# Vector-engine layer-norm stages regrouped, and the upper limit of the edge windows' start column changed

A Trainium2 kernel in raw Bass, reviewed for correctness before it was run.

## The reference

~~~python
import numpy as np
import jax
import jax.numpy as jnp
def _softmax(x, axis=-1):
    return jax.nn.softmax(x, axis=axis)
def _gelu(x):
    return jax.nn.gelu(x, approximate=True)
def _silu(x):
    return jax.nn.silu(x)
def _sigmoid(x):
    return jax.nn.sigmoid(x)
def _layernorm(x, axis=-1, eps=1e-05):
    m = jnp.mean(x, axis=axis, keepdims=True)
    v = jnp.var(x, axis=axis, keepdims=True)
    return (x - m) / jnp.sqrt(v + eps)
def _scatter_add(tgt, idx, src, axis=0):
    return tgt.at[idx].add(src)
def _segment_sum(src, seg, n):
    return jax.ops.segment_sum(src, seg, n)
kernel_name = 'mk_gnn_preln_d4_gnn_r32_779d95'
def setup_inputs(seed: int=0):
    np.random.seed(seed)
    _w = jnp.asarray
    def _rec_inputs():
        import jax
        import jax.numpy as jnp
        _gk = jax.random.key(seed)
        x = -0.0005121 + 1.001 * jax.random.normal(jax.random.fold_in(_gk, 1), (50000, 64), jnp.float32)
        src = jax.random.randint(jax.random.fold_in(_gk, 2), (50000,), 0, 50000, jnp.int32)
        dst = jnp.minimum((50000 * jax.random.uniform(jax.random.fold_in(_gk, 3), (50000,)) ** 2.0).astype(jnp.int32), 49999)
        _o = jnp.argsort(dst, stable=True)
        src = src[_o]
        dst = dst[_o]
        edge_attr_3 = 0.000669165 + 0.999965 * jax.random.normal(jax.random.fold_in(_gk, 12), (50000, 3), jnp.float32)
        return (x, src, dst, edge_attr_3)
    x, src, dst, edge_attr_3 = _rec_inputs()
    def _L0_gnn_setup():
        import jax, jax.numpy as jnp
        import numpy as np
        N = 50000
        E = 25000
        D_IN = 64
        D_OUT = 64
        key = jax.random.key(seed)
        k1, k2, k3 = jax.random.split(key, 3)
        x = jax.random.normal(k1, (N, D_IN), dtype=jnp.float32)
        edge_index = jax.random.randint(k2, (2, E), 0, N, dtype=jnp.int32)
        W = jax.random.normal(k3, (D_OUT, D_IN), dtype=jnp.float32) * 0.05
        b = jnp.zeros((D_OUT,), dtype=jnp.float32)
        prelu_a = jnp.full((1,), 0.25, dtype=jnp.float32)
        return {'x': x, 'edge_index': edge_index, 'W': W, 'b': b, 'prelu_a': prelu_a}
    _L0_gnn_all = _L0_gnn_setup()
    _L0_gnn_in = {k: v for k, v in _L0_gnn_all.items() if k in ('W', 'b', 'prelu_a')}
    del _L0_gnn_all
    def _L1_gnn_setup():
        import jax, jax.numpy as jnp
        import numpy as np
        N_NODES = 50000
        N_EDGES = 25000
        D_IN = 64
        D_OUT = 64
        key = jax.random.key(seed)
        k1, k2, k3 = jax.random.split(key, 3)
        x = jax.random.normal(k1, (N_NODES, D_IN), dtype=jnp.float32)
        edge_index = jax.random.randint(k2, (2, N_EDGES), 0, N_NODES, dtype=jnp.int64)
        limit = np.sqrt(6.0 / (D_IN + D_OUT)).astype(np.float32)
        weight = jax.random.uniform(k3, (D_IN, D_OUT), dtype=jnp.float32, minval=-limit, maxval=limit)
        bias = jnp.zeros((D_OUT,), dtype=jnp.float32)
        return {'x': x, 'edge_index': edge_index, 'weight': weight, 'bias': bias}
    _L1_gnn_all = _L1_gnn_setup()
    _L1_gnn_in = {k: v for k, v in _L1_gnn_all.items() if k in ('weight', 'bias')}
    del _L1_gnn_all
    def _L2_gnn_setup():
        import jax, jax.numpy as jnp
        import numpy as np
        N_NODES = 50000
        N_EDGES = 25000
        IN_NF = 64
        HID_NF = 64
        OUT_NF = 64
        def _linear_init(key, fan_in, fan_out):
            kw, kb = jax.random.split(key)
            bound = 1.0 / np.sqrt(fan_in)
            W = jax.random.uniform(kw, (fan_in, fan_out), jnp.float32, -bound, bound)
            b = jax.random.uniform(kb, (fan_out,), jnp.float32, -bound, bound)
            return (W, b)
        key = jax.random.key(seed)
        ks = jax.random.split(key, 9)
        h = jax.random.normal(ks[0], (N_NODES, IN_NF), jnp.float32)
        edges_index = jax.random.randint(ks[1], (2, N_EDGES), 0, N_NODES, jnp.int64)
        coord_diff = jax.random.normal(ks[2], (N_EDGES, 3), jnp.float32)
        We1, be1 = _linear_init(ks[3], 2 * IN_NF + 1, HID_NF)
        We2, be2 = _linear_init(ks[4], HID_NF, HID_NF)
        Wa, ba = _linear_init(ks[5], HID_NF, 1)
        Wn1, bn1 = _linear_init(ks[6], HID_NF + IN_NF, HID_NF)
        Wn2, bn2 = _linear_init(ks[7], HID_NF, OUT_NF)
        return {'h': h, 'edges_index': edges_index, 'coord_diff': coord_diff, 'We1': We1, 'be1': be1, 'We2': We2, 'be2': be2, 'Wa': Wa, 'ba': ba, 'Wn1': Wn1, 'bn1': bn1, 'Wn2': Wn2, 'bn2': bn2}
    _L2_gnn_all = _L2_gnn_setup()
    _L2_gnn_in = {k: v for k, v in _L2_gnn_all.items() if k in ('We1', 'be1', 'We2', 'be2', 'Wa', 'ba', 'Wn1', 'bn1', 'Wn2', 'bn2')}
    del _L2_gnn_all
    def _L3_gnn_setup():
        import jax, jax.numpy as jnp
        import numpy as np
        N_NODES = 3125
        N_EDGES = 31250
        D_IN = 64
        D_OUT = 64
        key = jax.random.key(seed)
        k_x, k_e, k_w, k_b = jax.random.split(key, 4)
        x = jax.random.normal(k_x, (N_NODES, D_IN), dtype=jnp.float32)
        edge_index = jax.random.randint(k_e, (2, N_EDGES), 0, N_NODES, dtype=jnp.int64)
        deg = jax.ops.segment_sum(jnp.ones((N_EDGES,), jnp.float32), edge_index[1], num_segments=N_NODES)
        node_degrees = jnp.maximum(deg, 1.0)
        W = jax.random.normal(k_w, (D_OUT, D_IN), dtype=jnp.float32) * (1.0 / np.sqrt(D_IN))
        b = jax.random.normal(k_b, (D_OUT,), dtype=jnp.float32) * 0.01
        return {'x': x, 'edge_index': edge_index, 'node_degrees': node_degrees, 'W': W, 'b': b}
    _L3_gnn_all = _L3_gnn_setup()
    _L3_gnn_in = {k: v for k, v in _L3_gnn_all.items() if k in ('W', 'b')}
    del _L3_gnn_all
    return {'x': x, 'src': src, 'dst': dst, 'edge_attr_3': edge_attr_3, 'L0_gnn_W': _L0_gnn_in['W'], 'L0_gnn_b': _L0_gnn_in['b'], 'L0_gnn_prelu_a': _L0_gnn_in['prelu_a'], 'L1_gnn_weight': _L1_gnn_in['weight'], 'L1_gnn_bias': _L1_gnn_in['bias'], 'L2_gnn_We1': _L2_gnn_in['We1'], 'L2_gnn_be1': _L2_gnn_in['be1'], 'L2_gnn_We2': _L2_gnn_in['We2'], 'L2_gnn_be2': _L2_gnn_in['be2'], 'L2_gnn_Wa': _L2_gnn_in['Wa'], 'L2_gnn_ba': _L2_gnn_in['ba'], 'L2_gnn_Wn1': _L2_gnn_in['Wn1'], 'L2_gnn_bn1': _L2_gnn_in['bn1'], 'L2_gnn_Wn2': _L2_gnn_in['Wn2'], 'L2_gnn_bn2': _L2_gnn_in['bn2'], 'L3_gnn_W': _L3_gnn_in['W'], 'L3_gnn_b': _L3_gnn_in['b']}
def reference(x, src, dst, edge_attr_3, L0_gnn_W, L0_gnn_b, L0_gnn_prelu_a, L1_gnn_weight, L1_gnn_bias, L2_gnn_We1, L2_gnn_be1, L2_gnn_We2, L2_gnn_be2, L2_gnn_Wa, L2_gnn_ba, L2_gnn_Wn1, L2_gnn_bn1, L2_gnn_Wn2, L2_gnn_bn2, L3_gnn_W, L3_gnn_b):
    import jax
    import jax.numpy as jnp
    def _L0_gnn_ref(x, edge_index, W, b, prelu_a):
        import jax, jax.numpy as jnp
        import numpy as np
        N = 50000
        E = 25000
        D_IN = 64
        D_OUT = 64
        n = x.shape[0]
        row, col = (edge_index[0], edge_index[1])
        loop = jnp.arange(n, dtype=edge_index.dtype)
        row = jnp.concatenate([row, loop])
        col = jnp.concatenate([col, loop])
        ones = jnp.ones(row.shape[0], dtype=x.dtype)
        deg = jax.ops.segment_sum(ones, col, num_segments=n)
        dinv = jnp.where(deg > 0, jax.lax.rsqrt(deg), 0.0)
        norm = dinv[row] * dinv[col]
        h = x @ W.T
        msg = h[row] * norm[:, None]
        out = jax.ops.segment_sum(msg, col, num_segments=n) + b
        return jnp.where(out >= 0, out, prelu_a * out)
    def _L1_gnn_ref(x, edge_index, weight, bias):
        import jax, jax.numpy as jnp
        import numpy as np
        N_NODES = 50000
        N_EDGES = 25000
        D_IN = 64
        D_OUT = 64
        n = x.shape[0]
        loops = jnp.arange(n, dtype=edge_index.dtype)
        row = jnp.concatenate([edge_index[0], loops])
        col = jnp.concatenate([edge_index[1], loops])
        deg = jax.ops.segment_sum(jnp.ones_like(row, dtype=x.dtype), row, num_segments=n)
        deg_inv_sqrt = jnp.where(deg > 0, jax.lax.rsqrt(deg), jnp.zeros_like(deg))
        norm = deg_inv_sqrt[row] * deg_inv_sqrt[col]
        h = x @ weight
        out = jax.ops.segment_sum(h[row] * norm[:, None], col, num_segments=n)
        return out + bias
    def _L2_gnn_ref(h, edges_index, coord_diff, We1, be1, We2, be2, Wa, ba, Wn1, bn1, Wn2, bn2):
        import jax, jax.numpy as jnp
        import numpy as np
        N_NODES = 50000
        N_EDGES = 25000
        IN_NF = 64
        HID_NF = 64
        OUT_NF = 64
        def _linear_init(key, fan_in, fan_out):
            kw, kb = jax.random.split(key)
            bound = 1.0 / np.sqrt(fan_in)
            W = jax.random.uniform(kw, (fan_in, fan_out), jnp.float32, -bound, bound)
            b = jax.random.uniform(kb, (fan_out,), jnp.float32, -bound, bound)
            return (W, b)
        row = edges_index[0]
        col = edges_index[1]
        radial = jnp.sum(coord_diff ** 2, axis=1, keepdims=True)
        edge_in = jnp.concatenate([h[row], h[col], radial], axis=1)
        e = jax.nn.silu(edge_in @ We1 + be1)
        e = jax.nn.silu(e @ We2 + be2)
        att = jax.nn.sigmoid(e @ Wa + ba)
        e = e * att
        agg = jax.ops.segment_sum(e, row, num_segments=h.shape[0])
        node_in = jnp.concatenate([h, agg], axis=1)
        out = jax.nn.silu(node_in @ Wn1 + bn1) @ Wn2 + bn2
        return out
    def _L3_gnn_ref(x, edge_index, node_degrees, W, b):
        import jax, jax.numpy as jnp
        import numpy as np
        N_NODES = 3125
        N_EDGES = 31250
        D_IN = 64
        D_OUT = 64
        src, dst = (edge_index[0], edge_index[1])
        agg = jax.ops.segment_sum(x[src], dst, num_segments=x.shape[0])
        mean = agg / node_degrees[:, None]
        return mean @ W.T + b
    edge_index = jnp.stack([src, dst])
    deg = jnp.maximum(jax.ops.segment_sum(jnp.ones(dst.shape, jnp.float32), dst, num_segments=50000), 1.0)
    h = jnp.maximum(_layernorm(x, axis=-1), 0.0)
    x = x + _L0_gnn_ref(h, edge_index, L0_gnn_W, L0_gnn_b, L0_gnn_prelu_a)
    h = jnp.maximum(_layernorm(x, axis=-1), 0.0)
    x = x + _L1_gnn_ref(h, edge_index, L1_gnn_weight, L1_gnn_bias)
    h = jnp.maximum(_layernorm(x, axis=-1), 0.0)
    x = x + _L2_gnn_ref(h, edge_index, edge_attr_3, L2_gnn_We1, L2_gnn_be1, L2_gnn_We2, L2_gnn_be2, L2_gnn_Wa, L2_gnn_ba, L2_gnn_Wn1, L2_gnn_bn1, L2_gnn_Wn2, L2_gnn_bn2)
    h = jnp.maximum(_layernorm(x, axis=-1), 0.0)
    x = x + _L3_gnn_ref(h, edge_index, deg, L3_gnn_W, L3_gnn_b)
    return x
_drawn_inputs = setup_inputs
def setup_inputs(seed=0):
    import zlib
    import numpy as np
    out = dict(_drawn_inputs(seed))
    spreads = {'L0_gnn_b': (0.0, 0.1), 'L1_gnn_bias': (0.0, 0.1)}
    factors = {'edge_attr_3': 8.0,
     'L2_gnn_We1': 8.0,
     'L2_gnn_be1': 26.549,
     'L2_gnn_We2': 8.0,
     'L2_gnn_be2': 25.112,
     'L2_gnn_Wa': 8.0,
     'L2_gnn_bn1': 4.45,
     'L3_gnn_b': 6.66}
    for name, (base, spread) in spreads.items():
        noise = np.random.default_rng([zlib.crc32(name.encode()), seed]).standard_normal(out[name].shape)
        drawn = base * np.exp(spread * noise) if base else spread * noise
        out[name] = jnp.asarray(drawn.astype(out[name].dtype))
    for name, factor in factors.items():
        out[name] = (out[name] * factor).astype(out[name].dtype)
    return out
~~~

## The kernel before

This version passed the check below.

Parts that the change does not touch are left out, as marked.

~~~python
from contextlib import ExitStack
import concourse.bass as bass
from concourse import mybir
F32 = mybir.dt.float32
F16 = mybir.dt.float16
BF16 = mybir.dt.bfloat16
I32 = mybir.dt.int32
ALU = mybir.AluOpType
ACT = mybir.ActivationFunctionType
AX = mybir.AxisListType
P = 128
N = 50000
E = 50000
D = 64
C = 392
NODE_TILES = N // P
NODE_REST = N - NODE_TILES * P
EDGE_TILES = E // P
EDGE_REST = E - EDGE_TILES * P
ROWS = P * C
DUMP = ROWS
EPS = 1e-5
PAIRS = C // 2
RING = 7
CHUNK = 14
CHUNKS = C // CHUNK
CW = CHUNK * D
NRING = 4
ZW = CW // 2
WIN = 4
WP = WIN * P
WD = WIN * D
GROUPS = 4
GP = C // GROUPS
D3 = 3 * D
W2 = 2 * D
SHIFT = P.bit_length() - 1
L0, L1, L2, L3 = range(4)
def wait(eng, sem, value):
    if not (isinstance(value, int) and value <= 0):
        eng.wait_ge(sem, value)
def pipeline(eng, steps, ring, stages):
    most = max(lag for lag, _ in stages)
    peeled = max(1, -(-most // ring))
# ... lines 45 to 52 left out
    for s in range(most):
        for lag, stage in stages:
            if s < lag:
                stage(steps + s - lag, (s - lag) % ring, steps // ring + (s - lag) // ring)
def linker(eng, sem, before):
    count = [before]
    def link(ins):
# ... lines 60 to 63 left out
def gnn_kernel(nc, x, src, dst, edge_attr, W0, b0, prelu_a, W1, b1, We1, be1, We2, be2, Wa, ba,
               Wn1, bn1, Wn2, bn2, W3, b3, out):
    xs = nc.dram_tensor("x_scratch", [P, C * D], F32, kind="Internal").ap()
    table = [nc.dram_tensor(f"table{l}", [ROWS, D if l == L2 else D3], F32 if l == L2 else BF16,
                            kind="Internal").ap() for l in range(4)]
    acc = [nc.dram_tensor(f"acc{k}", [ROWS + P, D], F32, kind="Internal").ap() for k in range(2)]
    acc_s = nc.dram_tensor("acc_stragglers", [ROWS + P, D], F32, kind="Internal").ap()
    def by_partition(t):
        return t[0:ROWS, :].rearrange("(p t) d -> p (t d)", p=P)
    with ExitStack() as ctx:
        def sb(name, shape, dt=F32):
            return ctx.enter_context(nc.sbuf_tensor(name, shape, dt))
        def sem(name):
            return ctx.enter_context(nc.semaphore(name))
# ... lines 78 to 104 left out
        ARENA = 20 * CW + 8 * CHUNK
# ... lines 106 to 154 left out
        psum = ctx.enter_context(nc.psum_tensor("psum", [P, 8, 512], F32))
# ... lines 156 to 166 left out
        p_nT = [flat[:, 2048 * 0 + 1024 * k:1024 * k + CW] for k in range(2)]
        p_nO = [flat[:, 2048 + 1024 * k:2048 + 1024 * k + CW] for k in range(2)]
        x_copied, edges_loaded, weights_loaded = sem("x_copied"), sem("edges_loaded"), sem("weights_loaded")
        pad_clear, iota_done, setup_step, degree_rooted = (sem(n) for n in
# ... lines 171 to 175 left out
        f_ready, f_gathered, f_spread, f_step, f_equal, f_summed, f_message, f_added, f_back, pool_through = (
            sem(n) for n in ("f_ready", "f_gathered", "f_spread", "f_step", "f_equal", "f_summed", "f_message",
                             "f_added", "f_back", "pool_through"))
        high_kept, rest_made, middle_kept, low_made = (
            sem(n) for n in ("high_kept", "rest_made", "middle_kept", "low_made"))
        inverted = sem("inverted")
        x_in = [sem(f"x_in{k}") for k in range(NRING)]
        x_stored = [sem(f"x_stored{k}") for k in range(NRING)]
        scaled, agg_clear = sem("scaled"), sem("agg_clear")
        flipped, flip_copied = sem("flipped"), sem("flip_copied")
        squares = sem("attr_squares")
        meta_ready, onehot, counted = sem("meta_ready"), sem("onehot"), sem("counted")
        ranked, distance, target_made = sem("ranked"), sem("distance"), sem("target_made")
        rows_ready = sem("rows_ready")
        gathered = [sem(f"gathered{s}") for s in range(RING)]
        key_spread, equal, summed, msg_ready = (sem(n) for n in ("key_spread", "equal", "summed", "msg_ready"))
        added = [sem(f"added{k}") for k in range(2)]
        flipped_rows, rows_T, radial_term = sem("flipped_rows"), sem("rows_T"), sem("radial_term")
        mlp1, sig1, act1, mlp2, sig2, act2 = (sem(n) for n in ("mlp1", "sig1", "act1", "mlp2", "sig2", "act2"))
        natural, att_ready, weighted = sem("natural"), sem("att_ready"), sem("weighted")
        loaded = [sem(f"loaded{k}") for k in range(NRING)]
        agg_T, agg_T_kept, agg_out = sem("agg_T"), sem("agg_T_kept"), sem("agg_out")
        z_out, z_sig, z_ready = sem("z_out"), sem("z_sig"), sem("z_ready")
        rectified, x_new = sem("rectified"), sem("x_new")
        rstd_inverted, factor_ready = sem("rstd_inverted"), sem("factor_ready")
        x_part, x_sum, var_sum, mean_ready = (sem(n) for n in
                                                         ("x_part", "x_sum", "var_sum", "mean_ready"))
        centred, squared, var_ready, rstd_ready, h_ready = (sem(n) for n in
                                                            ("centred", "squared", "var_ready", "rstd_ready", "h_ready"))
        stored = [sem(f"stored{k}") for k in range(NRING)]
        out_stored = sem("out_stored")
        HALF = CHUNKS // NRING
        TOTAL = 16 * HALF
        counts_plus, hist_closed = sem("counts_plus"), sem("hist_closed")
        wait_over, wait_over_v, wait_over_s = sem("wait_over"), sem("wait_over_v"), sem("wait_over_s")
        meta_built, weights_clear = sem("meta_built"), sem("weights_clear")
        x_by_tile = x[0:NODE_TILES * P, :].rearrange("(t p) d -> p t d", p=P)
        out_by_tile = out[0:NODE_TILES * P, :].rearrange("(t p) d -> p t d", p=P)
        xs_by_tile = xs.rearrange("p (t d) -> p t d", d=D)
        def pair(t, j):
            return t[:, j * W2:(j + 1) * W2]
        def cols(c):
            return bass.ds(c * CHUNK, CHUNK)
        def spread(t, n):
            return t.unsqueeze(2).to_broadcast([P, n, D])
        def grid(t, n=CHUNK):
            return t.rearrange("p (t d) -> p t d", d=D) if len(t.shape) == 2 else t
        def agg_of(c):
            return agg[:, bass.ds(c * CW, CW)]
        SPLIT = {0: 0, 1: 1, 3: 2}
        def parts_of(n, slot, k):
            return (n_p3 if n == 3 else n_p)[slot % 2].rearrange("p (t d) -> p t d", d=D3)[:, :, k * D:(k + 1) * D]
        def last_use(q, slot):
            return q if slot == 0 else q - 1
        KEYED = {L0: 0, L1: 1, L3: 2}
        tables_in = [1, 1, 2, 1]
        gathers_before = [16 * 2 * (PAIRS // RING) * sum(tables_in[:l]) for l in range(4)]
        Z_PARTS = C * D // ZW
        ZEROED = 16 * 2 * (Z_PARTS + 1)
        X_PARTS = 13
        X_COPIES = 16 * (X_PARTS + 3)
        EDGE_LOADS = 16 * 3 * 3
        WEIGHT_LOADS = 16 * (2 * len(mats) + 2 + 1 + 8 + 1 + 6 + 2)
        STRAGGLER_ADDS = C + 2
        block = ctx.enter_context(nc.Block())
        @block.sync
        def _(sp):
            in_groups = (GROUPS - 1) * GP
            for tile, a, w in ((s_key[0], dst, 1), (s_key[1], src, 1), (s_attr, edge_attr, 3)):
                flat_ = a if w == 1 else a.rearrange("n d -> (n d)")
                T = P * w
# ... lines 247 to 254 left out
            for tile, a, w in ((s_key[0], dst, 1), (s_key[1], src, 1), (s_attr, edge_attr, 3)):
                flat_ = a if w == 1 else a.rearrange("n d -> (n d)")
                T = P * w
# ... lines 258 to 269 left out
            for n in range(5):
# ... lines 271 to 290 left out
                def load_x(c, slot, turn, n=n):
                    if not (isinstance(c, int) and c < NRING):
# ... lines 293 to 297 left out
                        sp.sem_inc(wait_over_s, 1)
                    sp.dma_start(n_x[slot], xs[:, bass.ds(c * CW, CW)]).then_inc(x_in[slot], 16)
                def store_x(c, slot, turn, n=n):
                    sp.wait_ge(x_new, (n - 1) * CHUNKS + c + 1)
                    sp.sem_inc(wait_over_s, 1)
                    if n < 4:
                        sp.dma_start(xs[:, bass.ds(c * CW, CW)], n_x[slot]).then_inc(x_stored[slot], 16)
                        return
                    last_chunk = isinstance(c, int) and c == CHUNKS - 1
                    count_ = NODE_TILES - c * CHUNK if last_chunk else CHUNK
                    sp.dma_start(out_by_tile[:, bass.ds(c * CHUNK, count_), :],
                                 grid(n_x[slot])[:, 0:count_, :]).then_inc(x_stored[slot], 16)
                    if last_chunk:
                        sp.dma_start(out[NODE_TILES * P:N, :],
                                     grid(n_x[slot])[0:NODE_REST, count_, :]).then_inc(out_stored, 16)
                def store_rows(c, slot, turn, n=n):
                    if n == 2:
# ... lines 315 to 330 left out
        def _(pool):
# ... lines 332 to 335 left out
            for n in range(5):
                def centre(c, slot, turn, n=n):
                    pool.wait_ge(mean_ready, n * CHUNKS + c + 1)
                    if not (isinstance(c, int) and c < NRING):
                        if n == 2:
# ... lines 341 to 353 left out
                def rstd(c, slot, turn):
                    pool.wait_ge(var_ready, 3 * CHUNKS + c + 1)
                    nc.gpsimd.tensor_tensor(n_v[slot], n_v[slot], expo[:, 0:1].to_broadcast([P, CHUNK]),
                                            ALU.pow).then_inc(rstd_ready, 1)
                if n < 4:
                    lag = 2 if n else 1
                    pipeline(pool, CHUNKS, NRING, ([(lag + 4, low), (lag + 3, rest_of)] if n in SPLIT else []) +
                             [(lag, centre)] + ([(lag + 1, rstd)] if n == 3 else []))
                if n < 4:
                    l = n
                    def gather(q, slot, turn, l=l):
                        pool.wait_ge(rows_ready, l * PAIRS + q + 1)
                        pool.sem_inc(wait_over, 1)
                        for k in range(tables_in[l]):
                            for j in range(2):
# ... lines 369 to 374 left out
                                ).then_inc(gathered[slot], 16)
                    def add(q, slot, turn):
                        pool.wait_ge(msg_ready, q + 1)
                        pool.wait_ge(target_made, q + 1)
                        for j in range(2):
                            wait(pool, added[j], 16 * q)
                            pool.sem_inc(wait_over, 1)
                            nc.gpsimd.indirect_dma_start(
                                out=acc[j][:, :],
                                out_offset=bass.IndirectOffsetOnAxis(ap=e_sct[slot][:, j:j + 1], axis=0),
                                in_=e_msg[slot][:, j * D:(j + 1) * D], in_offset=None,
                                compute_op=ALU.add).then_inc(added[j], 16)
                    if l == L2:
                        pool.wait_ge(zeroed, ZEROED)
# ... lines 389 to 395 left out
                    with pool.If(any_missed > 0):
# ... lines 397 to 399 left out
                        with pool.Fori(0, C) as a:
# ... lines 401 to 408 left out
                            nc.gpsimd.indirect_dma_start(
                                out=acc_s[:, :], out_offset=bass.IndirectOffsetOnAxis(ap=f_tgt[:, 0:1], axis=0),
                                in_=f_msg, in_offset=None, compute_op=ALU.add).then_inc(f_added, 16)
                        pool.wait_ge(f_added, 16 * STRAGGLER_ADDS * (w + 1))
                        pool.dma_start(agg[:, :], by_partition(acc_s)).then_inc(f_back, 16)
# ... lines 414 to 416 left out
        def _(act):
# ... lines 418 to 447 left out
            def degree_root(k):
                act.wait_ge(counts_plus, k + 1)
                nc.scalar.activation(root_, dinv[k][:, :], ACT.Sqrt).then_inc(degree_rooted, 1)
            degree_root(0)
            for n in range(5):
                def keep_T(c, slot, turn, n=n):
# ... lines 454 to 457 left out
                    else:
                        wait(act, agg_out, g - 1)
                    last = nc.scalar.copy(n_T[slot % 2], p_nT[0 if n == 3 else slot % 2])
                    if n == 3:
                        last = nc.scalar.copy(n_y[slot % 2], p_nT[1])
                    last.then_inc(agg_T_kept, 1)
                def rectify(c, slot, turn):
                    act.wait_ge(agg_out, c + 1)
                    wait(act, x_new, c - 1)
                    nc.scalar.activation(n_r[slot % 2], p_nO[slot % 2], ACT.Relu, scale=-1.0)
                    nc.scalar.activation(n_y[slot % 2], p_nO[slot % 2], ACT.Relu).then_inc(rectified, 1)
                def z_sigmoid(c, slot, turn):
                    act.wait_ge(z_out, c + 1)
                    wait(act, agg_out, 2 * CHUNKS + c - 1)
                    nc.scalar.activation(n_r[slot % 2], p_nO[0], ACT.Sigmoid, bias=bn1c[:, 0:1]).then_inc(z_sig, 1)
                def square(c, slot, turn, n=n):
                    act.wait_ge(centred, n * CHUNKS + c + 1)
                    wait(act, var_ready, n * CHUNKS + c)
                    nc.scalar.activation(n_s, n_q[slot], ACT.Square).then_inc(squared, 1)
                def root(c, slot, turn, n=n):
                    act.wait_ge(var_ready, n * CHUNKS + c + 1)
                    nc.scalar.activation(n_v[slot], n_v[slot], ACT.Sqrt).then_inc(rstd_ready, 1)
                def high(c, slot, turn, n=n):
                    act.wait_ge(h_ready, n * CHUNKS + c + 1)
# ... lines 482 to 485 left out
                def middle(c, slot, turn, n=n):
                    act.wait_ge(rest_made, SPLIT[n] * CHUNKS + c + 1)
                    nc.scalar.copy(parts_of(n, slot, 1), grid(n_q[slot])).then_inc(middle_kept, 1)
                lag = 2 if n else 1
                stages = [(1, keep_T)] if n == 3 else []
# ... lines 491 to 546 left out
                if l == L2:
                    pipeline(act, PAIRS, RING, [(0, rows), (2, keep_rows_T), (3, sigmoid2), (2, sigmoid1),
                                                (3, attention), (3, message)])
                elif l == L0:
                    pipeline(act, PAIRS, RING, [(0, rows), (0, index_load(1))])
                    degree_root(1)
# ... lines 553 to 555 left out
        def _(dve):
            tail = 96
            for t in s_key:
                nc.vector.memset(t[tail:GP, (GROUPS - 1) * P:], P * C - 1)
            nc.vector.memset(s_attr[tail:GP, (GROUPS - 1) * P * 3:], 0.0).then_inc(pad_clear, 1)
            for name in mats:
                nc.vector.memset(bd[name][:, :], 0.0)
            nc.vector.memset(ext[:, P:P + 2], 0.0).then_inc(weights_clear, 1)
            nc.vector.memset(ones[:, :], 1.0)
            nc.vector.memset(zero[:, :], 0.0).then_inc(zero_ready, 1)
            link = linker(dve, setup_step, 0)
            dve.wait_ge(iota_done, 1)
            link(nc.vector.tensor_copy(colf[:, :], tmpi[0][:, 0:P]))
            link(nc.vector.tensor_copy(col16[:, :], tmpi[0]))
            link(nc.vector.tensor_copy(pcol[:, :], e_int[0][:, 0:1]))
            link(nc.vector.tensor_copy(dumprow[:, :], e_int[0][:, 1:2]))
            nc.vector.tensor_scalar(ident, colf[:, :], pcol[:, 0:1], None, ALU.is_equal)
            nc.vector.tensor_scalar(tri[:, :], colf[:, :], pcol[:, 0:1], None, ALU.is_lt)
            dve.wait_ge(edges_loaded, EDGE_LOADS)
            nc.vector.tensor_copy(s_val[1][0:GP, :], s_key[1][0:GP, :])
            link(nc.vector.tensor_copy(s_val[0][0:GP, :], s_key[0][0:GP, :]))
            low, lowi, start = s_low[0:GP, :], s_lowi[0:GP, :], s_from[0:GP, :]
            link(nc.vector.tensor_reduce(low, s_val[0][0:GP, :].rearrange("p (k e) -> p k e", e=P), axis=AX.X,
                                         op=ALU.min))
            link(nc.vector.tensor_copy(lowi, low))
            link(nc.vector.tensor_scalar(lowi, lowi, SHIFT, None, ALU.arith_shift_right))
            link(nc.vector.tensor_copy(start, lowi))
            link(nc.vector.tensor_scalar(start, start, float(C - WIN), None, ALU.min))
            dve.wait_ge(squares, 1)
            nc.vector.tensor_reduce(s_val[2][0:GP, :], s_attr[0:GP, :].rearrange("p (t d) -> p t d", d=3),
                                    axis=AX.X, op=ALU.add).then_inc(staged, 1)
            dve.wait_ge(unrolled, 1)
            for k in range(2):
                row, dist, part_, col = (meta[k][:, :, j] for j in range(4))
                raw, bits = tmpi[0][:, 0:C], tmpi[1][:, 0:C]
                link(nc.vector.tensor_copy(raw, p_set[k]))
                link(nc.vector.tensor_scalar(bits, raw, P - 1, None, ALU.bitwise_and))
                link(nc.vector.tensor_copy(part_, bits))
                link(nc.vector.tensor_scalar(bits, raw, SHIFT, None, ALU.arith_shift_right))
                link(nc.vector.tensor_copy(col, bits))
                link(nc.vector.scalar_tensor_tensor(out=row, in0=part_, scalar=float(C), in1=col,
                                                    op0=ALU.mult, op1=ALU.add))
                link(nc.vector.tensor_copy(index[k][:, :], row))
                link(nc.vector.tensor_scalar(dist, row, dumprow[:, 0:1], None, ALU.subtract))
            link(nc.vector.tensor_tensor(krel[:, :], meta[0][:, :, 3], p_set[3], ALU.subtract))
            link(nc.vector.scalar_tensor_tensor(out=krel[:, :], in0=krel[:, :], scalar=float(P),
                                                in1=meta[0][:, :, 2], op0=ALU.mult, op1=ALU.add))
            link(nc.vector.scalar_tensor_tensor(out=missed[:, :], in0=krel[:, :], scalar=float(WP),
                                                in1=meta[0][:, :, 1], op0=ALU.is_ge, op1=ALU.mult))
            link(nc.vector.tensor_scalar(tmp, p_set[3], float(D), None, ALU.mult))
            link(nc.vector.tensor_copy(window[:, :], tmp))
            nc.vector.tensor_copy(radial[:, :], p_set[2]).then_inc(meta_built, 1)
            nc.vector.tensor_reduce(furthest, krel[:, :], axis=AX.X, op=ALU.max).then_inc(furthest_made, 1)
            dve.wait_ge(furthest_flipped, 1)
            link(nc.vector.tensor_reduce(furthest1[0:1, :], p_far, axis=AX.X, op=ALU.max))
            link(nc.vector.tensor_scalar(furthest1[0:1, :], furthest1[0:1, :], float(WP), None, ALU.is_ge))
            nc.vector.tensor_copy(flag[:, :], furthest1[0:1, :]).then_inc(flag_ready, 1)
            def one_hots(k):
                def stage(q, slot, turn):
# ... lines 615 to 618 left out
                    for j in range(2):
                        nc.vector.tensor_scalar(buf[:, j * P:(j + 1) * P], col16[:, 0:P],
                                                e_meta[slot][:, 4 * j + 2:4 * j + 3], None, ALU.is_equal)
                        last = nc.vector.tensor_scalar(buf[:, 2 * P + j * C:2 * P + (j + 1) * C], col16[:, 0:C],
                                                       e_meta[slot][:, 4 * j + 3:4 * j + 4], None, ALU.is_equal)
                    last.then_inc(onehot, 1)
                return stage
            def finalise(k):
                dve.wait_ge(hist_closed, k + 1)
                last = nc.vector.tensor_scalar(dinv[k][:, :], p_hist, 1.0, None, ALU.add)
                last.then_inc(counts_plus, 1)
                if k == 0:
                    link(nc.vector.tensor_scalar(rdeg[:, :], p_hist, 1.0, None, ALU.max))
                    link(nc.vector.reciprocal(rdeg[:, :], rdeg[:, :]))
            pipeline(dve, PAIRS, RING, [(0, one_hots(0))])
            finalise(0)
            dve.wait_ge(weights_loaded, WEIGHT_LOADS)
            for m, name in enumerate(("W0", "W3")):
                dve.wait_ge(flipped, 2)
                nc.vector.tensor_copy(bd[name][:, :], p_sum[m])
            nc.vector.tensor_scalar(nalpha[:, :], alpha[:, :], -1.0, None, ALU.mult).then_inc(flip_copied, 1)
            dve.wait_ge(flip_copied, 1)
            for n in range(5):
                def scale(c, slot, turn, n=n):
                    factor = {1: dinv[0], 2: dinv[1], 4: rdeg}[n]
                    wait(dve, agg_T, (n - 1) * CHUNKS + c - 1)
                    nc.vector.tensor_tensor(grid(n_a[0][slot % 2]), grid(agg_of(c)),
                                            spread(factor[:, cols(c)], CHUNK), ALU.mult).then_inc(scaled, 1)
                def combine(c, slot, turn):
                    dve.wait_ge(loaded[slot], 16 * 3 * (turn + 1))
                    nc.vector.tensor_tensor(n_a[0][slot % 2], n_a[0][slot % 2], n_a[1][slot % 2],
                                            ALU.add).then_inc(scaled, 1)
                def activate_z(c, slot, turn):
                    dve.wait_ge(z_sig, c + 1)
                    nc.vector.scalar_tensor_tensor(out=n_r[slot % 2], in0=p_nO[0], scalar=bn1c[:, 0:1],
                                                   in1=n_r[slot % 2], op0=ALU.add,
                                                   op1=ALU.mult).then_inc(z_ready, 1)
                def residual(c, slot, turn, n=n):
                    dve.wait_ge(x_in[slot], TOTAL * n + 16 * (turn + 1))
                    if n == 1:
                        dve.wait_ge(rectified, c + 1)
                        y = n_y[slot % 2]
                    else:
                        dve.wait_ge(agg_out, (n - 1) * CHUNKS + c + 1)
                        y = p_nO[1 if n == 3 else slot % 2]
                    nc.vector.tensor_tensor(n_x[slot], n_x[slot], y,
                                            ALU.add).then_inc(x_part if n in (1, 3) else x_new, 1)
                def residual_rest(c, slot, turn, n=n):
                    xc = n_x[slot]
                    dve.wait_ge(x_part, (CHUNKS if n == 3 else 0) + c + 1)
                    if n == 1:
                        nc.vector.scalar_tensor_tensor(out=xc, in0=n_r[slot % 2], scalar=nalpha[:, 0:1], in1=xc,
                                                       op0=ALU.mult, op1=ALU.add).then_inc(x_new, 1)
                    else:
                        nc.vector.tensor_tensor(grid(xc), grid(xc), bias_n[:, :].unsqueeze(1).to_broadcast(
                            [P, CHUNK, D]), ALU.add).then_inc(x_new, 1)
                def total(c, slot, turn, n=n):
                    if n:
                        dve.wait_ge(x_new, (n - 1) * CHUNKS + c + 1)
                    else:
                        dve.wait_ge(x_in[slot], 16 * (turn + 1))
                    dve.sem_inc(wait_over_v, 1)
                    nc.vector.tensor_reduce(n_m[slot], grid(n_x[slot]), axis=AX.X, op=ALU.add).then_inc(x_sum, 1)
                def mean(c, slot, turn, n=n):
                    dve.wait_ge(x_sum, n * CHUNKS + c + 1)
                    nc.vector.tensor_scalar(n_m[slot], n_m[slot], 1.0 / D, None, ALU.mult).then_inc(mean_ready, 1)
                def square_sum(c, slot, turn, n=n):
                    dve.wait_ge(squared, n * CHUNKS + c + 1)
                    dve.sem_inc(wait_over_v, 1)
                    nc.vector.tensor_reduce(n_v[slot], grid(n_s), axis=AX.X, op=ALU.add).then_inc(var_sum, 1)
                def variance(c, slot, turn, n=n):
                    dve.wait_ge(var_sum, n * CHUNKS + c + 1)
                    nc.vector.tensor_scalar(n_v[slot], n_v[slot], 1.0 / D, EPS, ALU.mult,
                                            ALU.add).then_inc(var_ready, 1)
                def invert(c, slot, turn, n=n):
                    dve.wait_ge(rstd_ready, n * CHUNKS + c + 1)
                    nc.vector.reciprocal(n_v[slot], n_v[slot]).then_inc(rstd_inverted, 1)
                def node_factor(c, slot, turn, n=n):
                    dve.wait_ge(rstd_inverted, n * CHUNKS + c + 1)
                    nc.vector.tensor_tensor(n_v[slot], n_v[slot], dinv[n][:, cols(c)],
                                            ALU.mult).then_inc(factor_ready, 1)
                def normalise(c, slot, turn, n=n):
                    ready = {0: factor_ready, 1: factor_ready, 2: rstd_inverted, 3: rstd_ready}[n]
                    dve.wait_ge(ready, n * CHUNKS + c + 1)
                    nc.vector.scalar_tensor_tensor(out=grid(agg_of(c)) if n < 2 else grid(n_q[slot]),
                                                   in0=grid(n_q[slot]), scalar=0.0,
                                                   in1=spread(n_v[slot], CHUNK), op0=ALU.max,
                                                   op1=ALU.mult).then_inc(h_ready, 1)
                if n < 2:
                    dve.wait_ge(degree_rooted, n + 1)
                    link = linker(dve, inverted, 5 * n)
                    link(nc.vector.reciprocal(root_, root_))
                    link(nc.vector.tensor_tensor(step_, root_, root_, ALU.mult))
                    link(nc.vector.tensor_tensor(step_, step_, dinv[n][:, :], ALU.mult))
                    link(nc.vector.tensor_scalar(step_, step_, -0.5, 1.5, ALU.mult, ALU.add))
                    link(nc.vector.tensor_tensor(dinv[n][:, :], root_, step_, ALU.mult))
                if n - 1 in KEYED:
                    dve.wait_ge(pool_through, KEYED[n - 1] + 1)
                lag = 2 if n else 1
                stages = {
                    0: [(3, invert), (1, total), (3, node_factor), (2, square_sum), (1, mean), (3, normalise),
                        (2, variance)],
                    1: [(0, scale), (4, invert), (4, node_factor), (4, normalise), (2, residual),
                        (2, residual_rest), (2, total), (2, mean), (3, square_sum), (3, variance)],
                    2: [(0, scale), (4, invert), (4, normalise), (2, residual), (2, total), (2, mean),
                        (3, square_sum), (3, variance)],
                    3: [(0, combine), (4, normalise), (2, residual), (2, residual_rest), (2, total), (2, mean),
                        (3, square_sum), (3, variance), (1, activate_z)],
                    4: [(0, scale), (2, residual)]}[n]
                pipeline(dve, CHUNKS, NRING, stages)
                if n == 4:
                    break
                l = n
                def window_one_hots(q, slot, l=l):
                    g = KEYED[l] * PAIRS + q
                    dve.wait_ge(rows_ready, l * PAIRS + q + 1)
                    if not (isinstance(g, int) and g < 2):
                        dve.wait_ge(window_summed, g - 1)
                    for j in range(2):
                        last = nc.vector.tensor_scalar(e_win[third[slot]][:, j * WP:(j + 1) * WP], col16[:, :],
                                                       e_flt[slot][:, j:j + 1], None, ALU.is_equal)
                    last.then_inc(window_hot, 1)
                def fold(q, slot, starts, between=None, l=l):
                    g = KEYED[l] * PAIRS + q
                    dve.wait_ge(window_summed, g + 1)
                    for j in range(2):
                        if j and between:
                            between()
                        if not (isinstance(g, int) and 2 * g + j == 0):
                            dve.wait_ge(folded, 2 * g + j)
                        at = agg[:, bass.ds(starts[2 * slot + j], WD)]
                        nc.vector.tensor_tensor(at, at, p_win[third[slot]][:, j * WD:(j + 1) * WD],
                                                ALU.add).then_inc(folded, 1)
                def turn_of(t, hot_stage=None, final=False):
                    starts = nc.values_load_multi_w_load_instructions(
                        window[0:1, bass.ds(t * (2 * RING), 2 * RING)], engines=(mybir.EngineType.DVE,), min_val=0,
                        max_val=(C - WIN) * D,
                        skip_runtime_bounds_check_because="the set-up keeps every start within 0..(C - WIN) * D")[1]
                    for s in range(RING):
                        if not (final and s == RING - 1):
                            window_one_hots(t * RING + s + 1, (s + 1) % RING)
                        fold(t * RING + s, s, starts,
                             (lambda s=s: hot_stage(t * RING + s, s, t)) if hot_stage else None)
                def stragglers(l=l):
                    w = KEYED[l]
                    with dve.Fori(0, C) as a:
# ... lines 765 to 769 left out
                        nc.vector.tensor_scalar(f_flt[:, 0:1], f_flt[:, 1:2], dumprow[:, 0:1], None,
                                                ALU.add).then_inc(f_ready, 1)
                        dve.wait_ge(f_spread, g + 1)
                        nc.vector.scalar_tensor_tensor(
                            out=f_junk, in0=p_key[0][:, 0:P], scalar=f_flt[:, 0:1], in1=tri[:, :],
                            op0=ALU.is_equal, op1=ALU.mult, accum_out=f_rank[:, 0:1]).then_inc(f_step, 1)
                        nc.vector.tensor_scalar(f_eq, p_key[0][:, 0:P], f_flt[:, 0:1], None,
                                                ALU.is_equal).then_inc(f_equal, 1)
                        dve.wait_ge(f_step, 3 * g + 2)
                        nc.vector.scalar_tensor_tensor(
                            out=f_rank[:, 0:1], in0=f_rank[:, 0:1], scalar=0.0, in1=f_flt[:, 1:2],
                            op0=ALU.is_equal, op1=ALU.mult).then_inc(f_step, 1)
                        dve.wait_ge(f_step, 3 * g + 3)
                        nc.vector.tensor_scalar(f_tgt[:, 0:1], f_rank[:, 0:1], dumprow[:, 0:1], None, ALU.add)
                        dve.wait_ge(f_summed, g + 1)
                        nc.vector.tensor_copy(f_msg, p_sum[0][:, 0:D]).then_inc(f_message, 1)
                def equality(q, slot, turn):
# ... lines 787 to 798 left out
                    nc.vector.scalar_tensor_tensor(
                        out=e_rank[slot], in0=e_rank[slot], scalar=0.0, in1=e_flt[slot][:, 1:4:2],
                        op0=ALU.is_equal, op1=ALU.mult).then_inc(distance, 1)
                    dve.wait_ge(distance, q + 1)
                    nc.vector.tensor_scalar(e_sct[slot], e_rank[slot], dumprow[:, 0:1], None,
                                            ALU.add).then_inc(target_made, 1)
                def radial_part(q, slot, turn):
                    dve.wait_ge(rows_ready, L2 * PAIRS + q + 1)
                    nc.vector.tensor_tensor(grid(e_X[slot]), wrad[:, :].unsqueeze(1).to_broadcast([P, 2, D]),
                                            spread(e_flt[slot][:, 4:6], 2), ALU.mult).then_inc(radial_term, 1)
                def silu1(q, slot, turn):
                    dve.wait_ge(sig1, q + 1)
                    wait(dve, mlp2, last_use(q, slot))
                    nc.vector.scalar_tensor_tensor(out=e_h1[slot % 2], in0=p_mlp[0], scalar=be1c[:, 0:1],
                                                   in1=e_sig1[slot % 2], op0=ALU.add,
                                                   op1=ALU.mult).then_inc(act1, 1)
                def silu2(q, slot, turn):
                    dve.wait_ge(sig2, q + 1)
                    wait(dve, natural, last_use(q, slot))
                    nc.vector.scalar_tensor_tensor(out=e_h2[slot % 2], in0=p_mlp[1], scalar=be2c[:, 0:1],
                                                   in1=e_sig2[slot % 2], op0=ALU.add,
                                                   op1=ALU.mult).then_inc(act2, 1)
                def weigh(q, slot, turn):
                    dve.wait_ge(att_ready, q + 1)
                    nc.vector.tensor_tensor(grid(e_raw[slot]), grid(p_nat[:, 0:P]), spread(e_att[slot], 2),
                                            ALU.mult).then_inc(weighted, 1)
                if l == L2:
                    nc.vector.memset(agg[:, 3 * CW:], 0.0)
# ... lines 827 to 848 left out
        def _(pe):
# ... lines 850 to 880 left out
            for n in range(5):
# ... lines 882 to 892 left out
                def product(c, slot, turn, n=n):
# ... lines 894 to 896 left out
                    else:
                        wait(pe, x_part if n == 3 else x_new, (1 if n == 3 else n - 1) * CHUNKS + c - (0 if n == 3 else 1))
                    dest = p_nO[1 if n == 3 else slot % 2]
                    rows_T_ = (n_r if n == 3 else n_T)[slot % 2]
                    for j in range(CHUNK // 2):
# ... lines 902 to 904 left out
                        if n != 3:
                            last = nc.tensor.matmul(pair(dest, j), ones[:, :], bias[n - 1][:, :], start=False, stop=True)
                    last.then_inc(agg_out, 1)
                def node_mlp(c, slot, turn):
                    pe.wait_ge(agg_T_kept, 2 * CHUNKS + c + 1)
# ... lines 910 to 1000 left out
_INS = ['x', 'src', 'dst', 'edge_attr_3', 'L0_gnn_W', 'L0_gnn_b', 'L0_gnn_prelu_a', 'L1_gnn_weight', 'L1_gnn_bias',
        'L2_gnn_We1', 'L2_gnn_be1', 'L2_gnn_We2', 'L2_gnn_be2', 'L2_gnn_Wa', 'L2_gnn_ba', 'L2_gnn_Wn1',
        'L2_gnn_bn1', 'L2_gnn_Wn2', 'L2_gnn_bn2', 'L3_gnn_W', 'L3_gnn_b']
def kernel(**inputs):
# ... lines 1005 to 1010 left out
    for name in _INS:
        a = _np.ascontiguousarray(inputs[name])
        arrays[f"in_{name}"] = a
        args.append(nc.dram_tensor(f"in_{name}", a.shape, _mybir.dt.from_np(a.dtype), kind="ExternalInput").ap())
    out = nc.dram_tensor("out_x", (N, D), F32, kind="ExternalOutput").ap()
# ... lines 1016 to 1019 left out
~~~

## The change

The residual and mean steps become one pipeline stage, the two variance steps become another, and the reciprocal and degree factor move into `normalise`. One chained semaphore, `norm_step`, replaces `rstd_inverted` and `factor_ready`. The lags of the pipeline stay the same. Window starts are now limited to column 200, so edges with later destinations leave the four-column window and go through the existing straggler scatter.

~~~diff
--- before.py
+++ after.py
@@ -196,11 +196,10 @@
         loaded = [sem(f"loaded{k}") for k in range(NRING)]
         agg_T, agg_T_kept, agg_out = sem("agg_T"), sem("agg_T_kept"), sem("agg_out")
         z_out, z_sig, z_ready = sem("z_out"), sem("z_sig"), sem("z_ready")
         rectified, x_new = sem("rectified"), sem("x_new")
-        rstd_inverted, factor_ready = sem("rstd_inverted"), sem("factor_ready")
-        x_part, x_sum, var_sum, mean_ready = (sem(n) for n in
-                                                         ("x_part", "x_sum", "var_sum", "mean_ready"))
+        x_part, x_sum, var_sum, norm_step, mean_ready = (sem(n) for n in
+                                                         ("x_part", "x_sum", "var_sum", "norm_step", "mean_ready"))
         centred, squared, var_ready, rstd_ready, h_ready = (sem(n) for n in
                                                             ("centred", "squared", "var_ready", "rstd_ready", "h_ready"))
         stored = [sem(f"stored{k}") for k in range(NRING)]
         out_stored = sem("out_stored")
@@ -579,9 +578,9 @@
                                          op=ALU.min))
             link(nc.vector.tensor_copy(lowi, low))
             link(nc.vector.tensor_scalar(lowi, lowi, SHIFT, None, ALU.arith_shift_right))
             link(nc.vector.tensor_copy(start, lowi))
-            link(nc.vector.tensor_scalar(start, start, float(C - WIN), None, ALU.min))
+            link(nc.vector.tensor_scalar(start, start, 200.0, None, ALU.min))
             dve.wait_ge(squares, 1)
             nc.vector.tensor_reduce(s_val[2][0:GP, :], s_attr[0:GP, :].rearrange("p (t d) -> p t d", d=3),
                                     axis=AX.X, op=ALU.add).then_inc(staged, 1)
             dve.wait_ge(unrolled, 1)
@@ -653,54 +652,50 @@
                     nc.vector.scalar_tensor_tensor(out=n_r[slot % 2], in0=p_nO[0], scalar=bn1c[:, 0:1],
                                                    in1=n_r[slot % 2], op0=ALU.add,
                                                    op1=ALU.mult).then_inc(z_ready, 1)
                 def residual(c, slot, turn, n=n):
+                    g = (n - 1) * CHUNKS + c
+                    xc = n_x[slot]
                     dve.wait_ge(x_in[slot], TOTAL * n + 16 * (turn + 1))
                     if n == 1:
                         dve.wait_ge(rectified, c + 1)
-                        y = n_y[slot % 2]
-                    else:
-                        dve.wait_ge(agg_out, (n - 1) * CHUNKS + c + 1)
-                        y = p_nO[1 if n == 3 else slot % 2]
-                    nc.vector.tensor_tensor(n_x[slot], n_x[slot], y,
-                                            ALU.add).then_inc(x_part if n in (1, 3) else x_new, 1)
-                def residual_rest(c, slot, turn, n=n):
-                    xc = n_x[slot]
-                    dve.wait_ge(x_part, (CHUNKS if n == 3 else 0) + c + 1)
-                    if n == 1:
+                        nc.vector.tensor_tensor(xc, xc, n_y[slot % 2], ALU.add).then_inc(x_part, 1)
+                        dve.wait_ge(x_part, c + 1)
                         nc.vector.scalar_tensor_tensor(out=xc, in0=n_r[slot % 2], scalar=nalpha[:, 0:1], in1=xc,
                                                        op0=ALU.mult, op1=ALU.add).then_inc(x_new, 1)
-                    else:
+                    elif n == 3:
+                        dve.wait_ge(agg_out, g + 1)
+                        nc.vector.tensor_tensor(xc, xc, p_nO[1], ALU.add).then_inc(x_part, 1)
+                        dve.wait_ge(x_part, CHUNKS + c + 1)
                         nc.vector.tensor_tensor(grid(xc), grid(xc), bias_n[:, :].unsqueeze(1).to_broadcast(
                             [P, CHUNK, D]), ALU.add).then_inc(x_new, 1)
-                def total(c, slot, turn, n=n):
+                    elif n:
+                        dve.wait_ge(agg_out, g + 1)
+                        nc.vector.tensor_tensor(xc, xc, p_nO[slot % 2], ALU.add).then_inc(x_new, 1)
+                    if n == 4:
+                        return
                     if n:
-                        dve.wait_ge(x_new, (n - 1) * CHUNKS + c + 1)
-                    else:
-                        dve.wait_ge(x_in[slot], 16 * (turn + 1))
+                        dve.wait_ge(x_new, g + 1)
                     dve.sem_inc(wait_over_v, 1)
-                    nc.vector.tensor_reduce(n_m[slot], grid(n_x[slot]), axis=AX.X, op=ALU.add).then_inc(x_sum, 1)
-                def mean(c, slot, turn, n=n):
+                    nc.vector.tensor_reduce(n_m[slot], grid(xc), axis=AX.X, op=ALU.add).then_inc(x_sum, 1)
                     dve.wait_ge(x_sum, n * CHUNKS + c + 1)
                     nc.vector.tensor_scalar(n_m[slot], n_m[slot], 1.0 / D, None, ALU.mult).then_inc(mean_ready, 1)
-                def square_sum(c, slot, turn, n=n):
-                    dve.wait_ge(squared, n * CHUNKS + c + 1)
+                def variance(c, slot, turn, n=n):
+                    g = n * CHUNKS + c
+                    dve.wait_ge(squared, g + 1)
                     dve.sem_inc(wait_over_v, 1)
                     nc.vector.tensor_reduce(n_v[slot], grid(n_s), axis=AX.X, op=ALU.add).then_inc(var_sum, 1)
-                def variance(c, slot, turn, n=n):
-                    dve.wait_ge(var_sum, n * CHUNKS + c + 1)
+                    dve.wait_ge(var_sum, g + 1)
                     nc.vector.tensor_scalar(n_v[slot], n_v[slot], 1.0 / D, EPS, ALU.mult,
                                             ALU.add).then_inc(var_ready, 1)
-                def invert(c, slot, turn, n=n):
-                    dve.wait_ge(rstd_ready, n * CHUNKS + c + 1)
-                    nc.vector.reciprocal(n_v[slot], n_v[slot]).then_inc(rstd_inverted, 1)
-                def node_factor(c, slot, turn, n=n):
-                    dve.wait_ge(rstd_inverted, n * CHUNKS + c + 1)
-                    nc.vector.tensor_tensor(n_v[slot], n_v[slot], dinv[n][:, cols(c)],
-                                            ALU.mult).then_inc(factor_ready, 1)
                 def normalise(c, slot, turn, n=n):
-                    ready = {0: factor_ready, 1: factor_ready, 2: rstd_inverted, 3: rstd_ready}[n]
-                    dve.wait_ge(ready, n * CHUNKS + c + 1)
+                    g = n * CHUNKS + c
+                    link = linker(dve, norm_step, {0: c * 2, 1: c * 2 + 2 * CHUNKS, 2: c + 4 * CHUNKS, 3: 0}[n])
+                    dve.wait_ge(rstd_ready, g + 1)
+                    if n < 3:
+                        link(nc.vector.reciprocal(n_v[slot], n_v[slot]))
+                    if n < 2:
+                        link(nc.vector.tensor_tensor(n_v[slot], n_v[slot], dinv[n][:, cols(c)], ALU.mult))
                     nc.vector.scalar_tensor_tensor(out=grid(agg_of(c)) if n < 2 else grid(n_q[slot]),
                                                    in0=grid(n_q[slot]), scalar=0.0,
                                                    in1=spread(n_v[slot], CHUNK), op0=ALU.max,
                                                    op1=ALU.mult).then_inc(h_ready, 1)
@@ -714,18 +709,16 @@
                     link(nc.vector.tensor_tensor(dinv[n][:, :], root_, step_, ALU.mult))
                 if n - 1 in KEYED:
                     dve.wait_ge(pool_through, KEYED[n - 1] + 1)
                 lag = 2 if n else 1
-                stages = {
-                    0: [(3, invert), (1, total), (3, node_factor), (2, square_sum), (1, mean), (3, normalise),
-                        (2, variance)],
-                    1: [(0, scale), (4, invert), (4, node_factor), (4, normalise), (2, residual),
-                        (2, residual_rest), (2, total), (2, mean), (3, square_sum), (3, variance)],
-                    2: [(0, scale), (4, invert), (4, normalise), (2, residual), (2, total), (2, mean),
-                        (3, square_sum), (3, variance)],
-                    3: [(0, combine), (4, normalise), (2, residual), (2, residual_rest), (2, total), (2, mean),
-                        (3, square_sum), (3, variance), (1, activate_z)],
-                    4: [(0, scale), (2, residual)]}[n]
+                stages = [(0, combine if n == 3 else scale)] if n else []
+                if n < 4:
+                    stages.append((lag + 2, normalise))
+                stages.append((lag, residual))
+                if n < 4:
+                    stages.append((lag + 1, variance))
+                if n == 3:
+                    stages.append((1, activate_z))
                 pipeline(dve, CHUNKS, NRING, stages)
                 if n == 4:
                     break
                 l = n
~~~

## The check

The check is the build for the chip, then a run in the instruction-level simulator with its race detector on. The run must end, and the outputs must be finite and agree with the reference within bounds. The ways it can end:

A. it passes
B. a data race: two accesses to the same memory (SBUF, PSUM or DRAM) that nothing orders, a PSUM bank conflict among them
C. a semaphore race: a wait that different increments can meet, or an increment or clear that is not ordered with a wait and can change what the wait sees
D. deadlock or hang: instructions wait on each other for ever, whether the build finds the cycle, the simulator stops, or the run times out
E. NaN or inf turns up in an output or on the way
F. wrong values: finite, but they differ from the reference by more than the check allows
G. a read of memory that was never written or still holds another tile's data, or an access out of bounds
H. the build refuses the kernel: no space, an operand or instruction that the hardware rules do not allow, or a check of the builder such as low-precision accumulation
I. the chip stops the program with an error

## The review, before the run

**Window start (most risk).** `start` is now limited to 200 instead of `C - WIN` = 388. A window covers 512 nodes, so from start 200 it ends at column 203. Destinations follow 50000·u², so columns from 204 upward hold about 28 % of the edges, near 13,900. The padding edges join them: key 50175 is column 391, partition 127, and `krel` becomes 191·128+127 = 24575.

These edges are not dropped. `krel` is recomputed from the limited start through `p_set[3]`. A value of 512 or more matches no entry of `col16`, so the window sum gets nothing from that edge. `missed` then holds `row - dumprow`, and `furthest` sets the flag that opens `pool.If(any_missed > 0)`. Each edge is counted exactly once. The largest address is 200·64, inside `max_val`.

**Straggler path.** With limit 388 these inputs should not enter it: late tiles span about 256 nodes and fit four columns. It probably ran zero trips before and now runs 392 trips in each of three layers.
- Target: `f_flt[:, 0:1]` is the row for a missed edge and a private dump row otherwise. The first edge of each equal group keeps its row and the others go to dump rows, so indices are unique within a scatter.
- `f_step`: the waits 3g+2 and 3g+3 fit three increments per trip, the first of them in lines not shown.
- `f_tgt` carries no increment, but the later `f_msg` copy on the same engine does (`f_message`).
- PSUM: `f_equal` comes after both reads of `p_key[0]`, and `f_summed` precedes the read of `p_sum[0]`.
- `f_added` closes at 16·394·(w+1), at most 18,912. C scatters leave two other DMAs per layer, plausibly the fill of `acc_s`.
- The copy back into `agg` uses row = p·C + t, the layout of `agg`. The next `scale` waits on `pool_through`.
- The three bf16 parts summed in fp32 suggest the same accuracy as the window path.

The hidden aliasing of `f_junk`, `f_eq` and `f_msg` deserves the least trust. `degree_root(1)` on ScalarE, or an early x load, could overlap them if they share arena bytes. The path is written as a complete fallback, and nothing visible shows such an overlap.

**`norm_step` counts.** CHUNKS is 28. Layer 0 links twice per chunk from 2c and ends at 56. Layer 1 starts at 2c+56 and ends at 112. Layer 2 links once from c+112 and ends at 140. Layer 3 never links. VectorE is the only incrementer and the only waiter.

**Other counts.** `x_part` still rises 28 times for n=1 and 28 for n=3. PE's wait of `CHUNKS + c` at n=3 is therefore still met by the add that reads `p_nO[1]`. `x_new` rises 28 times in each of n=1..4. `x_sum`, `var_sum`, `mean_ready`, `var_ready` and `h_ready` are unchanged.

**Deadlock from the new order.** `normalise` waits for `rstd_ready` before the mean of the newer chunk. The old lists also put `invert` (or `normalise` at n=3) ahead of `total`, so this dependency is not new. `variance` waits for `squared` of a chunk whose mean was made one step earlier. `activate_z` is still last, and `residual` at n=3 needs the z of the previous step.

**Hazards.** Read-after-write steps on one engine keep their waits: `x_part`, `x_new`, `x_sum`, `var_sum` and the links. `n_m[slot]` is rewritten four chunks later, after `squared` proved the old `centre` finished. `n_v[slot]` is rewritten after `normalise` on the same engine, with that engine's wait for a later increment of its own (`x_sum`) between the two. At n=0, `g` is negative but unused.

**Build.** One semaphore fewer is used. No visible line still names the removed ones. SBUF and PSUM use is unchanged.

**Run time.** About 1,176 serial straggler trips are added. That is slower, but bounded.

Chances: A 0.65, B 0.10, C 0.03, D 0.07, E 0.03, F 0.06, G 0.02, H 0.03, I 0.01.

Forecast: A

## The result

The version passed the check.

## Which parts matter

Each of these was run through the same check:

- the change without its part at lines 583 to 583 (from `link(nc.vector.tensor_scalar(start, start, float(C - WIN), None, ALU.m`) of the kernel before: passed the check

## Why

**Vector stages.** The run without the part at line 583 keeps the regrouped stages with the old limit `float(C - WIN)`, and it passed. The regrouping is therefore sound by itself under this check. The reasons below come from the code.

**`norm_step`.** VectorE both raises it and waits on it, from the base `{0: c * 2, 1: c * 2 + 2 * CHUNKS, 2: c + 4 * CHUNKS, 3: 0}[n]`. With CHUNKS = 28, layer 0 ends at 56, layer 1 runs from 56 to 112, and layer 2, with one link per chunk, runs from 112 to 140. Layer 3 makes no link. A base of `c * 2 + 4 * CHUNKS` in layer 2 would ask for 115 at the second chunk while the count could reach only 114, which is a hang. A layer 1 base without `2 * CHUNKS` would be met at once and leave `reciprocal` unordered with its reader. Both slips are not run.

**Waits on one engine.** The Trainium skill's "VectorE: DVE Perf Modes" says that the pipeline drain does not make a read after a write on the same engine safe. The merged stages keep a wait between each such pair: `x_part`, `x_new`, `x_sum`, `var_sum`, and the links.

**`x_part` seen from TensorE.** At n = 3, PE waits for `CHUNKS + c`. That is the increment of the previous chunk's add, the one that reads `p_nO[1]`. Raising `x_part` only behind the bias add would hang VectorE, because its wait for `CHUNKS + c + 1` stands in front of that add. Dropping the `x_part` increment alone from n = 1 would hang VectorE there, at the wait for `c + 1`; dropping that wait as well would leave the add unordered with its reader, and the count at n = 3 short by CHUNKS. None of these is run.

**Stage order.** For n = 1 to 4 the merged lists issue the work in the same order as the old ones. Only n = 0 changes: the factor and `normalise` of the older chunk are now issued before the total of the newer one, and the mean before the square sum. It waits for `rstd_ready`, which needs a variance issued in an earlier step, so no cycle forms.

**Window start.** The whole version, with limit 200, passed. A window from 200 covers columns 200 to 203. With destinations at 50000·u², about 28 % of the edges lie at column 204 or later. The window address and `krel` both come from `p_set[3]`, so they agree on the start. An edge with `krel` of 512 or more is outside the one-hot range. The same number sets `missed` (`scalar=float(WP)`, `ALU.is_ge`) and, through `furthest`, the flag for `pool.If(any_missed > 0)`. Window and fallback therefore divide the edges without a gap or overlap. Computing `krel` from a start other than the window's would have put sums in wrong rows or lost them. Raising the limit to C − 1 = 391 would reach 391·64 + 256 = 25,280, past `agg`'s 25,088 columns. Both are not run.

**Inside the fallback.** A missed edge with rank 0 keeps its row. Every other edge goes to `dumprow`. `f_added` closes at `16 * STRAGGLER_ADDS * (w + 1)` before the copy into `agg`, and VectorE then waits on `pool_through`.

**What the evidence does not settle.** No printed output shows how many fallback trips ran under either limit. That the old limit needs none follows only from the tile spans. Limit 200 with the old stages is not run. The storage shared by `f_junk`, `f_eq` and `f_msg`, and the bodies of several loops, lie in left-out lines. For those the evidence is the passed check itself: the run ended, the race detector reported nothing and the values agreed.

## On a chip

The fallback now carries real scatter-adds, and the Trainium skill's "DMA: Bandwidth & Descriptors" says that repeated destinations in one accumulating scatter keep one addend on trn2. The code avoids this by giving repeated edges `dumprow` targets, but nothing shown ran it on a chip. Nothing shown measures the time of the added serial trips either.

## The review in hindsight

The forecast was right. The deciding step was to follow the limited start past the line that sets it: "`krel` is recomputed from the limited start through `p_set[3]`". That turned an apparent loss of 28 % of the edges into a change of route, because the window, `missed` and the flag all use one number. The `norm_step` totals of 56, 112 and 140 closed the other likely fault.

The order argument was correct but looser than it could be. Comparing the old and new lists shows that for n = 1 to 4 the sequence of work is unchanged, so only n = 0 needed a deadlock argument about stage order.

The largest remaining doubt, aliasing of the fallback's buffers, rested on left-out lines and was rightly kept as a chance rather than a verdict.

## What to carry to other kernels

When a limit changes that decides which of two paths handles an item, check that both paths derive their split from the same stored value and that the second path is complete. Then count the items that move, because a seldom-used path can become a main one. When stages are merged and semaphores replaced by one chained count, write out the base and final value for each layer, and compare the issue order and the waits before and after: each reordering and each changed wait needs a deadlock argument.
